# A change to a kernel

A Trainium2 kernel in Tile. Each change is traced through the code before it is run; then its result is given, and at the end why.

## The inputs

From the reference program:

~~~python
kernel_name = 'mk_adj_resnorm_d2_adj_256_610800'
def setup_inputs(seed: int = 0):
    np.random.seed(seed)
    _w = jnp.asarray
    def _rec_inputs():
        import jax
        import jax.numpy as jnp
        _gk = jax.random.key(seed)
        x = -0.0005207 + 1.001 * jax.random.normal(jax.random.fold_in(_gk, 1), (8, 2048, 256), jnp.float32)
        _a = jax.random.bernoulli(jax.random.fold_in(_gk, 2), 0.0078125, (2048, 2048))
        _a = jnp.logical_or(_a, jnp.swapaxes(_a, -1, -2))
        _a = jnp.logical_or(_a, jnp.eye(2048, dtype=bool))
        adj = _a.astype(jnp.int32)
        return x, adj
    x, adj = _rec_inputs()
    def _L0_gnn_setup():
        import jax, jax.numpy as jnp
        import numpy as np
        import math
        CHUNK = 256
        NUM_HEADS = 4
        EPS = 1e-05
        key = jax.random.key(seed)
        ks = jax.random.split(key, 12)
        B, N, F = (4, 2048, 256)
        x = jax.random.normal(ks[0], (B, N, F), dtype=jnp.float32)
        adj_matrix = jax.random.randint(ks[1], (N, N), 0, 2, dtype=jnp.int32)
        s = 1.0 / math.sqrt(F)
        Wq = jax.random.normal(ks[2], (F, F), dtype=jnp.float32) * s
        bq = jnp.zeros((F,), dtype=jnp.float32)
        Wk = jax.random.normal(ks[3], (F, F), dtype=jnp.float32) * s
        bk = jnp.zeros((F,), dtype=jnp.float32)
        Wv = jax.random.normal(ks[4], (F, F), dtype=jnp.float32) * s
        bv = jnp.zeros((F,), dtype=jnp.float32)
        Wo = jax.random.normal(ks[5], (F, F), dtype=jnp.float32) * s
        bo = jnp.zeros((F,), dtype=jnp.float32)
        gamma = jnp.ones((F,), dtype=jnp.float32)
        beta = jnp.zeros((F,), dtype=jnp.float32)
        return {'x': x, 'adj_matrix': adj_matrix, 'Wq': Wq, 'bq': bq, 'Wk': Wk, 'bk': bk, 'Wv': Wv, 'bv': bv, 'Wo': Wo, 'bo': bo, 'gamma': gamma, 'beta': beta}
    _L0_gnn_all = _L0_gnn_setup()
    _L0_gnn_in = {k: v for k, v in _L0_gnn_all.items() if k in ('Wq', 'bq', 'Wk', 'bk', 'Wv', 'bv', 'Wo', 'bo', 'gamma', 'beta', )}
    del _L0_gnn_all
    def _L1_gnn_setup():
        import jax, jax.numpy as jnp
        import numpy as np
        B, N, IN_F = (8, 1024, 256)
        N_H, D_F = (4, 64)
        NEG_SLOPE = 0.2
        key = jax.random.key(seed)
        k1, k2, k3, k4 = jax.random.split(key, 4)
        h = jax.random.normal(k1, (B, N, IN_F), dtype=jnp.float32)
        adj = jax.random.randint(k2, (N, N), 0, 2, dtype=jnp.int32)
        W = jax.random.normal(k3, (IN_F, N_H * D_F), dtype=jnp.float32) * IN_F ** (-0.5)
        a = jax.random.normal(k4, (N_H, 2 * D_F), dtype=jnp.float32) * D_F ** (-0.5)
        return {'h': h, 'adj': adj, 'W': W, 'a': a}
    _L1_gnn_all = _L1_gnn_setup()
    _L1_gnn_in = {k: v for k, v in _L1_gnn_all.items() if k in ('W', 'a', )}
    del _L1_gnn_all
    return {
        "x": x,
        "adj": adj,
        "L0_gnn_Wq": _L0_gnn_in["Wq"],
        "L0_gnn_bq": _L0_gnn_in["bq"],
        "L0_gnn_Wk": _L0_gnn_in["Wk"],
        "L0_gnn_bk": _L0_gnn_in["bk"],
        "L0_gnn_Wv": _L0_gnn_in["Wv"],
        "L0_gnn_bv": _L0_gnn_in["bv"],
        "L0_gnn_Wo": _L0_gnn_in["Wo"],
        "L0_gnn_bo": _L0_gnn_in["bo"],
        "L0_gnn_gamma": _L0_gnn_in["gamma"],
        "L0_gnn_beta": _L0_gnn_in["beta"],
        "L1_gnn_W": _L1_gnn_in["W"],
        "L1_gnn_a": _L1_gnn_in["a"],
    }
~~~

## The kernel

This version passes the check below. Parts that the changes do not touch are left out, as marked.

~~~python
from contextlib import ExitStack
import concourse.bass as bass
import concourse.tile as tile
from concourse import mybir
from concourse.masks import make_identity
from concourse._compat import with_exitstack
F32 = mybir.dt.float32
BF16 = mybir.dt.bfloat16
I32 = mybir.dt.int32
I8 = mybir.dt.int8
U8 = mybir.dt.uint8
AF = mybir.ActivationFunctionType
ALU = mybir.AluOpType
AX = mybir.AxisListType
P = 128
CH = 512
# ... lines 17 to 36 left out
):
    nc = tc.nc
    B, N, F = x.shape
    H, D = a_src.shape
    NT = N // P
    NCH = N // CH
    KC = F // P
    HP = H // 2
    D1 = D + 1
    EPS = 1e-5
    SLOPE = 0.2
    CHUNK = 256
    NK = N // CHUNK
    KT = CHUNK // P
    QT = CH // P
# ... lines 52 to 54 left out
    assert D == 64 and KC == HP and 2 * D == P and sum(BANKS) == NT
    SQ = 32
    QS = HP * NK
    SLOTS = NCH * QS
    UNITS = [(m, h) for m in range(len(BANKS)) for h in range(H)]
# ... lines 60 to 81 stand in the diff
                mybir.EngineType.PE,
                mybir.EngineType.Activation,
                mybir.EngineType.DVE,
                mybir.EngineType.Pool,
                mybir.EngineType.SP,
            }
# ... lines 88 to 96 stand in the diff
    vaug = big.tile([P, NT, H, D1], F32, tag="vaug", name="vaug")
    clipD = [tc.dram_tile([P, NT, CH], I8, name=f"clipD{q}") for q in range(NCH)]
    edgeD = [tc.dram_tile([P, NT, n * P], U8, name=f"edgeD{m}") for m, n in enumerate(BANKS)]
    rowD = tc.dram_tile([B, H, N], F32, name="rowD")
    x1D = tc.dram_tile([B, N, F], F32, name="x1D")
    ctxD = tc.dram_tile([B, N, F], F32, name="ctxD")
# ... lines 103 to 106 left out
    def weights(ap, name):
        t = consts.tile([P, KC, F], F32, tag=name, name=name)
        nc.scalar.dma_start(out=t, in_=ap.rearrange("(c p) f -> p c f", p=P))
        return t
    def column(ap, name):
        t = consts.tile([P, KC], F32, tag=name, name=name)
        nc.scalar.dma_start(out=t, in_=ap.rearrange("(c p) -> p c", p=P))
        return t
    def row(ap, name):
        t = consts.tile([P, F], F32, tag=name, name=name)
# ... lines 117 to 121 left out
    wq_sb = weights(wqT, "wq_sb")
    bq_sb = column(bq, "bq_sb")
# ... lines 124 to 128 left out
    w1_sb = consts.tile([P, KC, F + 2 * H], F32, tag="w1_sb", name="w1_sb")
    nc.scalar.dma_start(out=w1_sb[:, :, :F], in_=w1.rearrange("(c p) f -> p c f", p=P))
    nhalf = consts.tile([P, QT], F32, tag="nhalf", name="nhalf")
    nc.gpsimd.memset(nhalf, -0.5)
    nc.gpsimd.memset(vaug[:, :, :, D:D1], 1.0)
    aa = []
    for a in (a_src, a_dst):
        a_sb = small.tile([P, F], F32, tag="acc", name="a_sb")
        nc.scalar.dma_start(out=a_sb, in_=a.rearrange("h d -> (h d)").partition_broadcast(P))
        aa.append(a_sb)
    def finish_constants():
        for k, a_sb in enumerate(aa):
            for c in range(KC):
                wa = small.tile([P, F], F32, tag="ee", name="wa")
                nc.vector.tensor_mul(wa, w1_sb[:, c, :F], a_sb)
                nc.vector.tensor_reduce(
                    w1_sb[:, c, F + k * H : F + (k + 1) * H],
                    wa.rearrange("p (h d) -> p h d", h=H),
# ... lines 147 to 153 stand in the diff
                lhsT=bv_sb[:, c : c + 1].to_broadcast([P, P]),
                rhs=wo_sb[:, c, :],
                start=(c == 0),
                stop=(c == KC - 1),
            )
        nc.vector.scalar_tensor_tensor(
# ... lines 160 to 165 stand in the diff
            outgoing.pop(0)()
    class Masks:
        def __init__(self):
            self.pieces = [
                (QT * q + u, m) for q in range(NCH) for m in range(len(BANKS)) for u in range(QT)
            ]
            self.raw, self.bits, self.done = [], [], []
            self.next = 0
        def step(self):
            send()
            if self.next < len(self.pieces):
                t, m = self.pieces[self.next]
                n, j0 = BANKS[m], FIRST[m]
                araw = ep.tile([P, WIDE * P], I32, tag="e", name="araw")
                nc.sync.dma_start(
                    out=araw[:, : n * P], in_=adj[t * P : (t + 1) * P, j0 * P : (j0 + n) * P]
                )
                self.raw.append((t, m, araw))
                self.next += 1
            if self.bits:
                t, m, ab = self.bits.pop(0)
                self.turn(t, m, ab)
            if len(self.raw) > 2 or (self.raw and self.next == len(self.pieces)):
                t, m, araw = self.raw.pop(0)
                w = BANKS[m] * P
                ab = small.tile([P, WIDE * P], BF16, tag="hh", name="ab")
                nc.vector.tensor_scalar(ab[:, :w], araw[:, :w], 0, None, ALU.not_equal)
                self.bits.append((t, m, ab))
        def left(self):
# ... lines 195 to 201 stand in the diff
            nc.vector.tensor_scalar(clip[:, :n], pm[:, :n], 2 * CLIP, -CLIP, ALU.mult, ALU.add)
            edge = small.tile([P, WIDE, P], U8, tag="hp", name="edge")
            nc.scalar.copy(edge[:, :n], pm[:, :n])
            q, u = t // QT, t % QT
            mi = max(k for k in range(len(BANKS)) if FIRST[k] <= t)
            at = (t - FIRST[mi]) * P
            def stores():
                nc.sync.dma_start(
                    out=clipD[q][:, j0 : j0 + n, u * P : (u + 1) * P], in_=clip[:, :n]
                )
                nc.sync.dma_start(out=edgeD[mi][:, j0 : j0 + n, at : at + P], in_=edge[:, :n])
            outgoing.append(stores)
    def by_node(dram, b, g):
        return dram[b, g * CH : (g + 1) * CH, :].rearrange("(t p) f -> p t f", p=P)
    def load_x(b, g, name):
        t = blocks.tile([P, QT, F], F32, tag="xb", name=name)
        nc.sync.dma_start(out=t, in_=by_node(x, b, g))
        return t
    def load_squares(dst, src):
        for c in range(src.shape[1] // P):
# ... lines 222 to 228 left out
        t = blocks.tile([P, KC, CH], F32, tag="xb", name=name)
        load_squares(t, dram[b, g * CH : (g + 1) * CH, :])
        return t
    def turned(t, name):
        dst = blocks.tile([P, KC, CH], F32, tag="xT", name=name)
        nc.vector.transpose(dst.rearrange("p c n -> p (c n)"), t.rearrange("p c n -> p (c n)"))
        return dst
    def transposed(src, name, copy=nc.scalar.copy):
        dst = blocks.tile([P, KC, CH], F32, tag="xT", name=name)
        pt = two_banks([P, KC, CH], "pt")
        for c in range(KC):
            for k in range(QT):
                nc.tensor.transpose(
                    pt[:, c, k * P : (k + 1) * P], src[:, k, c * P : (c + 1) * P], identf
                )
        copy(dst, pt)
        return dst
    def project(b, g):
        cols = slice(g * CH, (g + 1) * CH)
        st = {}
        def load():
            st["x"] = load_turned(x, b, g, "xp") if b else load_x(b, g, "xp")
        def turn():
            if b:
# ... lines 253 to 268 stand in the diff
                        stop=(kc == KC - 1),
# ... lines 270 to 276 stand in the diff
            for u in range(QT):
                for kc in range(KC):
                    nc.tensor.matmul(
                        pv[:, u, :],
                        lhsT=st["xT"][:, kc, u * P : (u + 1) * P],
                        rhs=wv_sb[:, kc, :],
                        start=(kc == 0),
                        stop=(kc == KC - 1),
                    )
            nc.scalar.copy(
                vaug[:, QT * g : QT * (g + 1), :, :D],
                pv.rearrange("p t (h d) -> p t h d", h=H),
            )
        return [
            load,
# ... lines 292 to 298 stand in the diff
    def load_slab(s):
        q, hp, c = where[s]
# ... lines 301 to 309 stand in the diff
            t = KT * c + u
            ps = two_banks([P, 2, CH], "ps")
            for k in range(2):
                rows = slice(k * D, (k + 1) * D)
                nc.tensor.matmul(
                    ps[:, k, :],
                    lhsT=kT[rows, hp, t * P : (t + 1) * P],
                    rhs=qT[rows, hp, cols],
                    start=True,
# ... lines 319 to 324 stand in the diff
            nc.vector.scalar_tensor_tensor(
                pr,
                pss[u],
                -CLIP,
                slab[:, u, :].unsqueeze(1).to_broadcast([P, 2, CH]),
# ... lines 330 to 332 left out
            probs[s].append(pr)
    def exps(s, u):
        pr = probs[s][u]
        nc.scalar.activation(pr, pr, AF.Exp, scale=0.125)
    def product(s, k, alone):
        q, hp, c = where[s]
        if k == 0:
            raws[s] = small.tile([P, 2, QT, D1], F32, tag="raw", name="raw")
        pool, tag = (psL, "psL") if alone and k else (psC, "psC")
        pc = pool.tile([P, QT, D1], F32, tag=tag, name="pc")
        for i in range(QT):
            for u in range(KT):
                for z in range(2):
                    nc.tensor.matmul(
                        pc[z * D : (z + 1) * D, i, :],
                        lhsT=probs[s][u][:, k, i * P + z * D : i * P + (z + 1) * D],
                        rhs=vaug[:, KT * c + u, 2 * hp + k, :],
                        start=(u == 0),
                        stop=(u == KT - 1),
                    )
        nc.scalar.copy(raws[s][:, k], pc)
    def normalize(s):
        q, hp, c = where[s]
        raw = raws.pop(s)
        del probs[s]
        rd = small.tile([P, 2, QT, 1], F32, tag="rd", name="rd")
        nc.vector.reciprocal(rd, raw[:, :, :, D:D1])
        if c == 0:
            accs[q, hp] = small.tile([P, QT, 2, D], F32, tag="acc", name="acc")
        accv = accs[q, hp].rearrange("p t k d -> p k t d")
        part = accv
        if c:
            part = small.tile([P, 2, QT, D], F32, tag="part", name="part", bufs=1)
        nc.gpsimd.tensor_mul(part, raw[:, :, :, :D], rd.to_broadcast([P, 2, QT, D]))
        if c:
            nc.gpsimd.tensor_add(accv, accv, part)
    sums = {}
    def send_context(b, q, hp):
        acc = accs.pop((q, hp))
        cols = slice(hp * P, (hp + 1) * P)
        nc.scalar.dma_start(
            out=by_node(ctxD, b, q)[:, :, cols], in_=acc.rearrange("p t k d -> p t (k d)")
        )
    def load_context(b, q, hp):
        t = small.tile([P, 1, CH], F32, tag="ctx", name="ctx", bufs=1)
        load_squares(t, ctxD[b, q * CH : (q + 1) * CH, hp * P : (hp + 1) * P])
        sums[q, hp] = t
    def turn_context(q, hp):
# ... lines 381 to 387 stand in the diff
            )
        nc.scalar.copy(qT[:, hp, q * CH : (q + 1) * CH], pt)
    class Norm:
        def __init__(self, src, name):
            self.src, self.name = src, name
            self.mv = small.tile([P, QT, 2], F32, tag="mv", name="mv_" + name)
        def stats(self, ks):
            sts = []
            for k in ks:
                st = small.tile([P, 6], F32, tag="st", name="st_" + self.name, bufs=4)
                nc.vector.bn_stats(st, self.src[:, k, :])
                sts.append(st)
            for k, st in zip(ks, sts):
                nc.vector.bn_aggr(self.mv[:, k, :], st)
            if ks[-1] == QT - 1:
                self.rs = small.tile([P, QT], F32, tag="rs", name="rs_" + self.name)
                self.off = small.tile([P, QT], F32, tag="off", name="off_" + self.name)
                nc.vector.tensor_scalar(self.rs, self.mv[:, :, 1], EPS, None, ALU.add)
                nc.vector.tensor_scalar(self.off, self.mv[:, :, 0], -1.0, None, ALU.mult)
                nc.gpsimd.tensor_tensor(self.rs, self.rs, nhalf, ALU.pow)
                nc.gpsimd.tensor_mul(self.off, self.off, self.rs)
        def apply(self, dst):
            for k in range(QT):
                nc.scalar.activation(
                    dst[:, k, :],
                    self.src[:, k, :],
                    AF.Identity,
                    bias=self.off[:, k : k + 1],
                    scale=self.rs[:, k : k + 1],
                )
    class Between:
# ... lines 419 to 425 stand in the diff
        def shift(self):
            row = beta_sb.unsqueeze(1).to_broadcast([P, QT, F])
            nc.vector.tensor_add(self.r, self.r, row)
        def output(self, us):
            n = len(us)
# ... lines 431 to 437 stand in the diff
                    nc.tensor.matmul(
                        po[:, k, :],
                        lhsT=qT[:, c, t * P : (t + 1) * P],
                        rhs=wo_sb[:, c, :],
                        start=(c == 0),
                        stop=(c == KC - 1),
                    )
            self.po = po
        def add(self, us):
            here = slice(us[0], us[0] + len(us))
            nc.vector.tensor_add(self.y[:, here, :], self.po, self.r[:, here, :])
            if us[0] == 0:
                self.a = Norm(self.y, "a")
        def scale(self):
            row = gamma_sb.unsqueeze(1).to_broadcast([P, QT, F])
# ... lines 453 to 456 left out
        def finish(self):
            self.b2.apply(self.y)
            nc.scalar.dma_start(out=by_node(x1D, self.b, self.g), in_=self.y)
        def load(self):
            self.t = load_turned(x1D, self.b, self.g, "x1t")
        def turn(self):
            self.x1T = turned(self.t, "x1T")
        def turn_all(self):
            self.x1T = transposed(self.y, "x1T")
# ... lines 466 to 472 stand in the diff
                for c in range(KC):
                    nc.tensor.matmul(
                        pw[:, k, : F + 2 * H],
                        lhsT=self.x1T[:, c, u * P : (u + 1) * P],
                        rhs=w1_sb[:, c, :],
                        start=(c == 0),
                        stop=(c == KC - 1),
                    )
            nc.scalar.copy(
                self.waug[:, t : t + n, :, :D],
                pw[:, :, :F].rearrange("p k (h d) -> p k h d", h=H),
            )
# ... lines 485 to 513 stand in the diff
        topb = top.unsqueeze(2).to_broadcast([P, H, NT])
        ed = small.tile([P, H, NT], F32, tag="ed", name="ed", bufs=1)
        gd = small.tile([P, H, NT], F32, tag="gd", name="gd")
# ... lines 517 to 528 stand in the diff
                rhs=identf[:H, :H],
                start=True,
                stop=True,
            )
            nc.vector.tensor_copy(top, pb[:, :H])
            nc.vector.tensor_add(s, s, topb)
            nc.vector.tensor_scalar(s, s, FAR, None, ALU.min)
            nc.scalar.activation(s, s, AF.Exp, scale=1.0 - SLOPE)
            nc.vector.tensor_sub(d, d, topb)
            nc.vector.tensor_scalar(d, d, -FAR, None, ALU.max)
# ... lines 539 to 545 stand in the diff
            nc.scalar.dma_start(out=rowD[b].rearrange("h (t p) -> (h t) p", p=P), in_=flat)
            nc.gpsimd.tensor_copy(waug[:, :, :, D], ed.rearrange("p h t -> p t h"))
            for h in range(H):
                nc.gpsimd.tensor_mul(
                    waug[:, :, h, :D],
                    waug[:, :, h, :D],
                    ed[:, h, :].unsqueeze(2).to_broadcast([P, NT, D]),
                )
        return gd, [most, spread, rows]
    class Layer1:
        def __init__(self, b, gd, waug):
# ... lines 557 to 559 left out
            self.tail = []
# ... lines 561 to 563 left out
        def load_row(self, n):
            if n < len(UNITS):
                m, h = UNITS[n]
                srow = small.tile([P, WIDE * P], F32, tag="srow", name="srow")
# ... lines 568 to 572 left out
        def load_edge(self, k):
            n, jg = k // (NT // JG), k % (NT // JG)
            if n < len(UNITS):
                m, _ = UNITS[n]
# ... lines 577 to 582 left out
        def make(self):
# ... lines 584 to 604 left out
        def use(self):
            k = self.used
            n, j = k // NT, k % NT
            m, h = UNITS[n]
            if j == 0:
                self.pa = psL.tile([P, CH], F32, tag="psL", name="pa")
            e = self.e.pop(k)
            for i in range(BANKS[m]):
                for z in range(2):
                    nc.tensor.matmul(
                        self.pa[z * D : (z + 1) * D, i * D1 : (i + 1) * D1],
                        lhsT=e[:, i * P + z * D : i * P + (z + 1) * D],
                        rhs=self.waug[:, j, h, :],
                        start=(j == 0 and i == 0),
                        stop=(j == NT - 1 and i == BANKS[m] - 1),
                        skip_group_check=True,
                    )
# ... lines 622 to 627 stand in the diff
                    self.tail.pop(0)
# ... lines 629 to 647 stand in the diff
                ee,
                1.0,
                hp,
# ... lines 651 to 656 stand in the diff
                self.make()
                self.use()
    class Close:
        def __init__(self, b, g):
            self.b, self.g = b, g
            self.h = h1[:, QT * g : QT * (g + 1), :]
            self.x = blocks.tile([P, QT, F], F32, tag="xb", name="x1g")
            nc.sync.dma_start(out=self.x, in_=by_node(x1D, b, g))
        def add(self):
# ... lines 666 to 674 stand in the diff
        def do(self, s, beside=True, behind=True):
            for g, step in self.table.get(s, ()):
                if step == "load" and behind:
                    self.of[g] = Close(self.b, g)
                elif step == "finish" and behind:
                    self.of[g].finish()
                elif step == "add" and beside:
                    self.of[g].add()
                elif step == "stats" and beside:
                    self.of[g].n.stats((0, 1, 2, 3))
    masks = Masks()
    groups = [project(0, g) for g in range(NCH)]
    groups[0][0]()
    groups[1][0]()
    for _ in range(2):
        masks.step()
    groups[0][1]()
    for g in range(NCH):
        _, _, keys, values, queries = groups[g]
        keys()
        masks.step()
        values()
        masks.step()
        if g + 1 < NCH:
            groups[g + 1][1]()
        if g + 2 < NCH:
# ... lines 701 to 706 stand in the diff
        -1: [(0, "load")],
# ... lines 708 to 715 stand in the diff
        10: [(2, "finish")],
        11: [(3, "add")],
        12: [(3, "stats")],
        13: [(3, "finish")],
    }
    CLOSING_ALONE = {
        -1: [(0, "load"), (1, "load")],
# ... lines 723 to 730 stand in the diff
        10: [(2, "finish")],
        11: [(3, "finish")],
    }
    ENDING = {
        25: [(0, "load")],
        28: [(0, "add")],
        29: [(0, "stats")],
        31: [(0, "finish")],
        46: [(1, "load")],
        49: [(1, "add")],
        50: [(1, "stats")],
        52: [(1, "finish")],
        SLOTS - 1: [(2, "load"), (3, "load")],
        SLOTS: [(2, "add"), (2, "stats"), (3, "add"), (3, "stats"), (2, "finish"), (3, "finish")],
    }
    lower = None
    for b in range(B):
# ... lines 748 to 825 stand in the diff
        def ctx():
            context(NCH - 1, 1)
        steps = [
            lambda: group.bias(),
            lambda: group.output(every),
            lambda: group.add(every),
            lambda: (group.shift(), group.a.stats(every)),
            lambda: group.a.apply(group.y),
            lambda: (group.scale(), group.again(), group.b2.stats(every)),
            lambda: group.finish(),
            lambda: group.turn_all(),
            lambda: group.values((0, 1)),
            lambda: group.values((2, 3)),
        ]
# ... lines 840 to 858 stand in the diff
            piece()
        send()
        lower = Layer1(b, gd, waug)
    closing, ending = Closing(B - 2, CLOSING_ALONE), Closing(B - 1, ENDING)
    closing.do(-1)
    for _ in range(STEP):
        lower.make()
    for s in range(SLOTS + 1):
        send()
        if s < SLOTS:
            lower.step()
        else:
            lower.rest(4)
        closing.do(s)
        ending.do(s)
    send()
def kernel(**inputs):
# ... lines 876 to 880 left out
    D = pick("L1_gnn_a").shape[1] // 2
# ... lines 882 to 911 left out
~~~

## The check

Each version is built for the chip and then run in the instruction-level simulator with its race detector on. The run must end, and the outputs must be finite and agree with the reference within bounds. A version can fail by a data race, a semaphore race, a deadlock, NaN or inf, wrong values, a read of memory that it has not written, or a refusal by the build. The simulator fills memory that was never written with NaN and refuses most reads of bytes that still belong to an earlier tile. Tile gives a tile its slot at its first write; tiles of one tag take their slots in the order in which the code first writes them, while other ready work may be reordered; a deadlock over slots is found when the kernel is built. The race detector takes semaphore waits and drains, with what follows from them, as order. Queue order serves between TensorE's matmuls and transposes, except in the row-tile case below; on another engine it does not order a compute instruction's write after an earlier compute instruction's read, whatever the distance. It also counts as data races, when nothing orders them, two engines on one PSUM bank and 32-partition quadrant, reads included; two matmuls from different row tiles of one tiling mode into one bank and quadrant; and two Pool instructions in which different Q7 cores both read or both write the same 16 partitions, the cores being counted from each operand's start partition. A wait on an engine's compute instruction covers its earlier compute instructions. Most reads of SBUF or PSUM bytes last written under another tensor's name are refused, padding included.

## Change 1, to the kernel above

~~~diff
--- before.py
+++ after.py
@@ -60,22 +60,23 @@
     FIRST = [sum(BANKS[:m]) for m in range(len(BANKS))]
     TILES = len(UNITS) * NT
     STEP = TILES // SLOTS
-    LATE = 14
+    LATE = 16
     WIDE = max(BANKS)
-    JG = 4
-    assert TILES == STEP * SLOTS and NT % JG == 0
+    JG = 2
+    PART = 2
+    assert TILES == STEP * SLOTS == 3 * PART * SLOTS // 2 and NT % JG == 0
+    assert LATE * STEP % NT == 0 and LATE % 2 == 0
     consts = ctx.enter_context(tc.tile_pool(name="consts", bufs=1))
     big = ctx.enter_context(tc.tile_pool(name="big", bufs=1))
-    prp = ctx.enter_context(tc.tile_pool(name="prp", bufs=4))
+    prp = ctx.enter_context(tc.tile_pool(name="prp", bufs=6))
     ep = ctx.enter_context(tc.tile_pool(name="ep", bufs=4))
     slabs = ctx.enter_context(tc.tile_pool(name="slabs", bufs=4))
-    edges = ctx.enter_context(tc.tile_pool(name="edges", bufs=3))
+    edges = ctx.enter_context(tc.tile_pool(name="edges", bufs=4))
     blocks = ctx.enter_context(tc.tile_pool(name="blocks", bufs=2))
     small = ctx.enter_context(tc.tile_pool(name="small", bufs=2))
     psA = ctx.enter_context(tc.tile_pool(name="psA", bufs=1, space=bass.MemoryType.PSUM))
     psC = ctx.enter_context(tc.tile_pool(name="psC", bufs=1, space=bass.MemoryType.PSUM))
-    psL = ctx.enter_context(tc.tile_pool(name="psL", bufs=2, space=bass.MemoryType.PSUM))
-    psM = ctx.enter_context(tc.tile_pool(name="psM", bufs=1, space=bass.MemoryType.PSUM))
+    psL = ctx.enter_context(tc.tile_pool(name="psL", bufs=1, space=bass.MemoryType.PSUM))
     ctx.enter_context(
         tc.manual_schedule(
             engines={
@@ -88,9 +89,9 @@
         )
     )
     turn_of = [0]
-    def two_banks(shape, name):
-        turn_of[0] ^= 1
-        return psA.tile(shape, F32, tag=f"psA{turn_of[0]}", name=name)
+    def two_banks(shape, name, dtype=F32):
+        turn_of[0] = (turn_of[0] + 1) % 3
+        return psA.tile(shape, dtype, tag=f"psA{turn_of[0]}", name=name)
     qT = big.tile([P, KC, N], F32, tag="qT", name="qT")
     kT = big.tile([P, KC, N], F32, tag="kT", name="kT")
     h1 = big.tile([P, NT, F], F32, tag="h1", name="h1")
@@ -147,7 +148,7 @@
                     AX.X,
                     ALU.add,
                 )
-        pb0 = psM.tile([P, CH], F32, tag="psM", name="pb0")
+        pb0 = two_banks([P, CH], "pb0")
         for c in range(KC):
             nc.tensor.matmul(
                 pb0[:, :F],
@@ -160,6 +161,7 @@
             bo_sb, pb0[:, :F], float(NK), bo_sb, op0=ALU.mult, op1=ALU.add
         )
         nc.vector.tensor_sub(beta_sb, beta_sb, bo_sb)
+    every = tuple(range(QT))
     outgoing = []
     def send():
         while outgoing:
@@ -195,7 +197,7 @@
             return self.next < len(self.pieces) or self.raw or self.bits
         def turn(self, t, m, ab):
             n, j0 = BANKS[m], FIRST[m]
-            pm = psL.tile([P, WIDE, P], BF16, tag="psL", name="pm")
+            pm = two_banks([P, WIDE, P], "pm", BF16)
             for k in range(n):
                 nc.tensor.transpose(pm[:, k, :], ab[:, k * P : (k + 1) * P], identb)
             clip = small.tile([P, WIDE, P], I8, tag="ee", name="clip")
@@ -253,16 +255,12 @@
                 st["xT"] = turned(st["x"], "xT")
             else:
                 st["xT"] = transposed(st["x"], "xT", nc.vector.tensor_copy)
-        def linear(dst, w, bias, apart=False):
-            if apart:
-                pps = [psL.tile([P, CH], F32, tag="psL", name="pp") for _ in range(KC)]
-            else:
-                pp = two_banks([P, KC, CH], "pp")
-                pps = [pp[:, c, :] for c in range(KC)]
+        def linear(dst, w, bias):
+            pp = two_banks([P, KC, CH], "pp")
             for c in range(KC):
                 for kc in range(KC):
                     nc.tensor.matmul(
-                        pps[c],
+                        pp[:, c, :],
                         lhsT=w[:, kc, c * P : (c + 1) * P],
                         rhs=st["xT"][:, kc, :],
                         start=(kc == 0),
@@ -270,7 +268,7 @@
                     )
             for c in range(KC):
                 nc.scalar.activation(
-                    dst[:, c, cols], pps[c], AF.Identity, bias=bias[:, c : c + 1]
+                    dst[:, c, cols], pp[:, c, :], AF.Identity, bias=bias[:, c : c + 1]
                 )
         def values():
             pv = two_banks([P, QT, F], "pv")
@@ -292,7 +290,7 @@
             turn,
             lambda: linear(kT, wk_sb, bk_sb),
             values,
-            lambda: linear(qT, wq_sb, bq_sb, b > 0 and g == NCH - 1),
+            lambda: linear(qT, wq_sb, bq_sb),
         ]
     where = [(s // QS, s % QS // NK, s % NK) for s in range(SLOTS)]
     slab_of, probs, raws, accs = {}, {}, {}, {}
@@ -301,9 +299,9 @@
         slab = slabs.tile([P, KT, CH], I8, tag="slab", name="slab")
         nc.sync.dma_start(out=slab, in_=clipD[q][:, KT * c : KT * (c + 1), :])
         slab_of[s] = slab
+    scored = {}
     def scores(s):
         q, hp, c = where[s]
-        slab = slab_of.pop(s)
         cols = slice(q * CH, (q + 1) * CH)
         pss = []
         for u in range(KT):
@@ -319,6 +317,9 @@
                     stop=True,
                 )
             pss.append(ps)
+        scored[s] = pss
+    def clip(s):
+        pss, slab = scored.pop(s), slab_of.pop(s)
         probs[s] = []
         for u in range(KT):
             pr = prp.tile([P, 2, CH], F32, tag="pr", name="pr")
@@ -381,7 +382,7 @@
         nc.vector.transpose(qT[:, hp, q * CH : (q + 1) * CH], sums.pop((q, hp))[:, 0, :])
     def context(q, hp):
         acc = accs.pop((q, hp))
-        pt = psM.tile([P, CH], F32, tag="psM", name="pt")
+        pt = two_banks([P, CH], "pt")
         for i in range(QT):
             nc.tensor.transpose(
                 pt[:, i * P : (i + 1) * P], acc[:, i].rearrange("p k d -> p (k d)"), identf
@@ -419,7 +420,7 @@
         def __init__(self, b, g, sd, waug):
             self.b, self.g, self.sd, self.waug = b, g, sd, waug
             self.r = load_x(b, g, "xg")
-            self.y = blocks.tile([P, QT, F], F32, tag="y", name="y")
+            self.y = blocks.tile([P, QT, F], F32, tag="y", name="y", bufs=1)
         def bias(self):
             row = bo_sb.unsqueeze(1).to_broadcast([P, QT, F])
             nc.vector.tensor_add(self.r, self.r, row)
@@ -431,7 +432,7 @@
             if n == QT:
                 po = two_banks([P, QT, F], "po")
             else:
-                po = psM.tile([P, 2, F], F32, tag="psM", name="po")
+                po = two_banks([P, 2, F], "po")
             for k, u in enumerate(us):
                 t = QT * self.g + u
                 for c in range(KC):
@@ -466,7 +467,7 @@
         def values(self, us):
             n, t = len(us), QT * self.g + us[0]
             if n == 1:
-                pw = psM.tile([P, 1, CH], F32, tag="psM", name="pw")
+                pw = two_banks([P, 1, CH], "pw")
             else:
                 pw = two_banks([P, 2, CH], "pw")
             for k, u in enumerate(us):
@@ -485,29 +486,24 @@
             nc.scalar.copy(
                 self.sd[:, :, t : t + n], pw[:, :, F : F + 2 * H].rearrange("p k x -> p x k")
             )
-    AHEAD = {12: lambda o: o.load()}
+    FIRST_OF = {4: lambda o: o.add(every)}
     BESIDE = {
         1: [lambda o: o.bias()],
-        4: [lambda o: o.add((0, 1))],
-        5: [lambda o: o.add((2, 3)), lambda o: o.a.stats((0, 1))],
+        5: [lambda o: o.a.stats((0, 1))],
         6: [lambda o: o.a.stats((2, 3)), lambda o: o.shift()],
         8: [lambda o: o.scale()],
         9: [lambda o: o.again(), lambda o: o.b2.stats((0, 1))],
         10: [lambda o: o.b2.stats((2, 3))],
-        14: [lambda o: o.turn()],
+        15: [lambda o: o.turn()],
     }
     BEHIND = {
-        3: lambda o: o.output((0, 1)),
-        4: lambda o: o.output((2, 3)),
+        3: lambda o: o.output(every),
         7: lambda o: o.a.apply(o.y),
         11: lambda o: o.finish(),
-        14: lambda o: o.values((0,)),
-        15: lambda o: o.values((1,)),
+        13: lambda o: o.load(),
+        15: lambda o: o.values((0, 1)),
     }
-    BESIDE_0 = {i: steps for i, steps in BESIDE.items() if i != 14} | {15: BESIDE[14]}
-    BEHIND_0 = {i: step for i, step in BEHIND.items() if i != 14} | {15: BEHIND[14]}
-    AFTER_0 = {i: lambda o, i=i: o.values((i + 1,)) for i in range(3)}
-    AFTER = {0: lambda o: o.values((2,)), 1: lambda o: o.values((3,))}
+    AFTER = {1: lambda o: o.values((2, 3))}
     def factors(b, sd, waug):
         s, d = sd[:, :H, :], sd[:, H:, :]
         top = small.tile([P, H], F32, tag="top", name="top")
@@ -517,12 +513,12 @@
         st = {}
         def most():
             nc.vector.tensor_reduce(top, d, AX.X, ALU.max)
-            pt = psM.tile([P, CH], F32, tag="psM", name="pt")
+            pt = two_banks([P, CH], "pt")
             nc.tensor.transpose(pt[:H, :P], top, identf)
             st["most"] = small.tile([H, 1], F32, tag="most", name="most")
             nc.vector.tensor_reduce(st["most"], pt[:H, :P], AX.X, ALU.max)
         def spread():
-            pb = psM.tile([P, CH], F32, tag="psM", name="pb")
+            pb = two_banks([P, CH], "pb")
             nc.tensor.matmul(
                 pb[:, :H],
                 lhsT=st["most"].to_broadcast([H, P]),
@@ -539,7 +535,7 @@
             nc.scalar.activation(ed, d, AF.Exp)
             nc.scalar.activation(gd, d, AF.Exp, scale=SLOPE - 1.0)
         def rows():
-            pr = psM.tile([P, CH], F32, tag="psM", name="pr1")
+            pr = two_banks([P, CH], "pr1")
             nc.tensor.transpose(pr[: H * NT, :P], s.rearrange("p h t -> p (h t)"), identf)
             flat = small.tile([H * NT, P], F32, tag="flat", name="flat", bufs=1)
             nc.scalar.copy(flat, pr[: H * NT, :P])
@@ -622,6 +618,7 @@
             self.used += 1
             if j == NT - 1:
                 self.tail.append(self.close(n, self.pa))
+                next(self.tail[-1])
         def rest(self, steps):
             for _ in range(steps):
                 if self.tail and next(self.tail[0], None) is None:
@@ -629,19 +626,20 @@
         def close(self, u, pa):
             m, h = UNITS[u]
             n = BANKS[m]
-            pav = pa[:, : n * D1].rearrange("p (k d) -> p k d", k=n)
+            hh = small.tile([P, n, D1], F32, tag="hh", name="hh")
+            nc.scalar.copy(hh, pa[:, : n * D1].rearrange("p (k d) -> p k d", k=n))
+            yield 1
             dn = small.tile([P, n, 1], F32, tag="dn", name="dn")
-            nc.vector.tensor_scalar(dn, pav[:, :, D:D1], 1e-30, None, ALU.max)
+            nc.vector.tensor_scalar(dn, hh[:, :, D:D1], 1e-30, None, ALU.max)
             nc.vector.reciprocal(dn, dn)
             yield 1
-            hh = small.tile([P, n, D], F32, tag="hh", name="hh")
             for k in range(n):
-                nc.scalar.activation(hh[:, k, :], pav[:, k, :D], AF.Copy, scale=dn[:, k, :])
+                nc.scalar.activation(hh[:, k, :D], hh[:, k, :D], AF.Copy, scale=dn[:, k, :])
             yield 1
             ee = small.tile([P, n, D], F32, tag="ee", name="ee")
-            nc.scalar.activation(ee, hh, AF.Exp)
+            nc.scalar.activation(ee, hh[:, :, :D], AF.Exp)
             hp = small.tile([P, n, D], F32, tag="hp", name="hp")
-            nc.scalar.activation(hp, hh, AF.Relu)
+            nc.scalar.activation(hp, hh[:, :, :D], AF.Relu)
             yield 1
             nc.vector.scalar_tensor_tensor(
                 h1[:, FIRST[m] : FIRST[m] + n, h * D : (h + 1) * D],
@@ -651,6 +649,15 @@
                 op0=ALU.min,
                 op1=ALU.add,
             )
+        def part(self, ahead):
+            self.rest(1)
+            for k in range(max(ahead, 1)):
+                if k < ahead:
+                    for _ in range(PART):
+                        self.make()
+                if k == 0:
+                    for _ in range(PART):
+                        self.use()
         def step(self):
             self.rest(1)
             for _ in range(STEP):
@@ -666,9 +673,10 @@
             nc.vector.tensor_add(self.h, self.h, self.x)
             self.n = Norm(self.h, "c")
         def finish(self):
-            o = blocks.tile([P, QT, F], F32, tag="y", name="o")
-            self.n.apply(o)
-            outgoing.append(lambda: nc.sync.dma_start(out=by_node(out, self.b, self.g), in_=o))
+            self.n.apply(self.x)
+            outgoing.append(
+                lambda: nc.sync.dma_start(out=by_node(out, self.b, self.g), in_=self.x)
+            )
     class Closing:
         def __init__(self, b, table):
             self.b, self.table, self.of = b, table, {}
@@ -701,6 +709,8 @@
             groups[g + 2][0]()
         queries()
         masks.step()
+        if g in (1, 2):
+            masks.step()
         if g == 1:
             finish_constants()
     CLOSING = {
@@ -708,8 +718,8 @@
         0: [(0, "add"), (1, "load")],
         1: [(0, "stats")],
         2: [(0, "finish")],
-        3: [(1, "add"), (2, "load")],
-        4: [(1, "stats")],
+        3: [(1, "add")],
+        4: [(1, "stats"), (2, "load")],
         5: [(1, "finish")],
         7: [(2, "add"), (3, "load")],
         8: [(2, "stats")],
@@ -723,8 +733,9 @@
         1: [(0, "add")],
         2: [(0, "stats"), (1, "add")],
         3: [(1, "stats")],
-        4: [(0, "finish"), (2, "load")],
-        5: [(1, "finish"), (3, "load")],
+        4: [(0, "finish")],
+        5: [(1, "finish"), (2, "load")],
+        6: [(3, "load")],
         7: [(2, "add")],
         8: [(2, "stats"), (3, "add")],
         9: [(3, "stats")],
@@ -748,78 +759,106 @@
         waug = blocks.tile([P, NT, H, D1], F32, tag="waug", name="waug")
         sd = small.tile([P, 2 * H, NT], F32, tag="sd", name="sd", bufs=1)
         if b == 0:
-            for s in range(3):
+            for s in range(4):
                 load_slab(s)
-            scores(0)
-            for u in range(KT):
-                exps(0, u)
+            for s in range(2):
+                scores(s)
+                clip(s)
+                for u in range(KT):
+                    exps(s, u)
         if lower:
-            for _ in range(STEP):
+            for _ in range(PART):
                 lower.make()
         closing = Closing(b - 2, CLOSING) if b > 1 else None
         if closing:
             closing.do(-1)
         group = None
-        beside, behind, after = (BESIDE, BEHIND, AFTER) if b else (BESIDE_0, BEHIND_0, AFTER_0)
-        for s in range(SLOTS):
+        for s in range(0, SLOTS, 2):
             q, hp, c = where[s]
             i = s % QS
+            more = s + 2 < SLOTS
+            alone = not lower or (b + 1 == B and s >= SLOTS - LATE)
             send()
-            if s + 3 < SLOTS:
-                load_slab(s + 3)
+            for k in (4, 5):
+                if s + k < SLOTS:
+                    load_slab(s + k)
             if i == 0:
                 before = group
                 group = Between(b, q - 1, sd, waug) if q else None
+            if s == SLOTS - 4 and b + 1 < B:
+                turns = [project(b + 1, g) for g in range(NCH)]
+                turns[0].pop(0)()
+            if s:
+                normalize(s - 1)
+            if group and i in FIRST_OF:
+                FIRST_OF[i](group)
+            def others(s):
+                i = s % QS
+                if i == 3 and q:
+                    turn_context(q - 1, 1)
+                if i == QS // 2 + 3:
+                    turn_context(q, 0)
+                if group:
+                    for step in BESIDE.get(i, ()):
+                        step(group)
+                elif closing:
+                    closing.do(s, behind=False)
+            def layer1(ahead):
+                if not lower:
+                    if ahead and masks.left():
+                        masks.step()
+                elif not alone:
+                    lower.part(ahead)
+            if more:
+                scores(s + 2)
+                scores(s + 3)
+                clip(s + 2)
+            elif b + 1 < B:
+                turns[0].pop(0)()
+            others(s)
+            product(s, 0, alone)
+            if more:
+                for u in range(KT):
+                    exps(s + 2, u)
+            layer1(2)
+            product(s, 1, alone)
+            if i == 0 and q:
+                send_context(b, q - 1, 1)
+            if i == QS // 2:
+                send_context(b, q, 0)
+            if not lower:
+                normalize(s)
+                if more:
+                    clip(s + 3)
+                others(s + 1)
+            layer1(0)
+            if lower:
+                normalize(s)
+                if more:
+                    clip(s + 3)
+                others(s + 1)
+            product(s + 1, 0, alone)
+            if more:
+                for u in range(KT):
+                    exps(s + 3, u)
+            layer1(1)
+            product(s + 1, 1, alone)
+            for i in (i, i + 1):
+                if before and i in AFTER:
+                    AFTER[i](before)
+                if group and i in BEHIND:
+                    BEHIND[i](group)
+                elif closing and not q:
+                    closing.do(s - s % QS + i, beside=False)
             if i == 1 and q:
                 load_context(b, q - 1, 1)
             if i == QS // 2 + 1:
                 load_context(b, q, 0)
-            if group and i in AHEAD:
-                AHEAD[i](group)
-            if s == SLOTS - 3 and b + 1 < B:
-                turns = [project(b + 1, g) for g in range(NCH)]
-                turns[0].pop(0)()
-            if s:
-                normalize(s - 1)
-            if s + 1 < SLOTS:
-                scores(s + 1)
-            if s == SLOTS - 1 and b + 1 < B:
-                turns[0].pop(0)()
-            if i == 3 and q:
-                turn_context(q - 1, 1)
-            if i == QS // 2 + 3:
-                turn_context(q, 0)
-            if group:
-                for step in beside.get(i, ()):
-                    step(group)
-            elif closing:
-                closing.do(s, behind=False)
-            product(s, 0, not lower)
-            if s + 1 < SLOTS:
-                for u in range(KT):
-                    exps(s + 1, u)
-            if lower:
-                if b + 1 < B or s < SLOTS - LATE:
-                    lower.step()
-            elif masks.left():
-                masks.step()
-            product(s, 1, not lower)
-            if before and i in after:
-                after[i](before)
-            if i == 0 and q:
-                send_context(b, q - 1, 1)
-            if i == QS // 2:
-                send_context(b, q, 0)
-            if group and i in behind:
-                behind[i](group)
-            elif closing and not q:
-                closing.do(s, beside=False)
         normalize(SLOTS - 1)
         send()
         before = group
         gd, fs = factors(b, sd, waug)
         group = None
-        every = tuple(range(QT))
         def begin():
             nonlocal group
             group = Between(b, NCH - 1, sd, waug)
@@ -840,19 +879,19 @@
         if b + 1 < B:
             (k0, v0, q0), (l1, t1, k1, v1, q1), (l2, t2, k2, v2, q2), (l3, t3, k3, v3, q3) = turns
             rest = [lambda: lower.rest(1)] if lower else []
-            first = [] if b else [lambda: before.values((1,))]
-            order = [begin, *rest, l1, *rest, *first, lambda: before.values((2, 3))]
-            order += [*rest, ctx, *rest, k0]
+            order = [begin, *rest, l1, *rest, lambda: before.values((2, 3)), *rest, ctx, *rest, k0]
             order += [steps[0], t1, steps[1], v0, steps[2], steps[3], l2, k1, steps[4], q0]
             order += [steps[5], v1, t2, l3, steps[6], q1, steps[7], k2, steps[8], steps[9], t3, v2]
-            order += [lambda: [load_slab(s) for s in range(3)], fs[0], q2, fs[1], k3, fs[2], v3]
-            order += [lambda: scores(0), q3, lambda: [exps(0, u) for u in range(KT)]]
+            order += [lambda: [load_slab(s) for s in range(4)], fs[0], q2, fs[1], k3, fs[2], v3]
+            order += [lambda: scores(0), lambda: clip(0), q3]
+            order += [lambda: [exps(0, u) for u in range(KT)], lambda: scores(1), lambda: clip(1)]
+            order += [lambda: [exps(1, u) for u in range(KT)]]
         else:
             step = lower.step
             order = [begin, lambda: before.values((2, 3)), steps[0], step, ctx, step, steps[1], step]
             order += [steps[2], step, steps[3], step, steps[4], step, steps[5], step, steps[6], step]
             order += [steps[7], step, steps[8], step, steps[9], step, fs[0], step, fs[1], step, fs[2]]
-            order += [step, lambda: lower.rest(4)]
+            order += [step, step, step, lambda: lower.rest(4)]
             assert sum(p is step for p in order) == LATE
         for piece in order:
             send()
~~~

### Trace

1. Hunks in order.
- Constants: LATE 16, JG 2, PART 2, new asserts; prp 4→6 slots, edges 3→4, psL 2→1, psM removed.
- `two_banks` rotates over three tags and takes a dtype. pb0, pm, pt, po, pw, pb and pr1 move to it.
- Two mask steps are added. `linear` loses `apart`. `clip(s)` is split from `scores(s)`.
- y gets bufs=1; step tables change. `close` first copies PSUM to hh.
- `part` is new. `Close.finish` writes into self.x. CLOSING loads move.
- The slot loop runs in pairs. Tail orders change.

2. Constants. QS=2*8=16, SLOTS=64, TILES=12*16=192, STEP=3. The assert gives 3*2*64/2=192. LATE*STEP=48, a multiple of 16. Steps in the last order: 3+5+5+3=16=LATE. The asserts hold.

3. PSUM. Three tags of two banks, plus psC 1 and psL 1, make 8. pm in BF16 is at most one bank inside a two-bank slot. Its transpose output has unit step and even 128-element runs, which is legal.

4. Does SBUF fit? Taking WIDE=6, where seven tiles per bank is the maximum:
- big: 16384*3+16640=65792.
- consts: about 14272, taking the hidden ones as four weights, three columns, three rows and two identities.
- prp 24576, ep 12288, slabs 4096, edges 6144.
- blocks: 8192+8192+4096+33280=53760.
- small: about 30144.
- Sum: 211072 against about 208 KiB.

The change itself adds 8192-4096-3072+64=1088 bytes. Lines of `make` are left out, so the total is an estimate. About 1.8 KB stays free.

5. Is there a slot cycle in the pair? `scores(s + 2)` takes tags A and B; `scores(s + 3)` takes C and A again, before `clip(s + 2)` is written. PE waits at the fourth tile for DVE's first clip. That clip reads tile one, already written. It needs a pr slot: live pr are s and s+1 (4), so two of six are free after `product(s-1,1)`, earlier on PE. DVE work ahead of it is `normalize(s - 1)` and `add(every)`, both fed by earlier PE and ACT work. DVE never waits on a later PE instruction, so no cycle closes with in-order engines. It would close only for a builder that schedules in one global order, and the stated rule lets other ready work proceed.

6. `clip(s + 3)` takes its pr after both products of s, so 4+2=6. Batch 0 adds pm between: tile 5 takes B, freed by `clip(s + 2)`; the second pm takes C, after `clip(s + 3)`. Both are read at once. po is written at the end of pair 2 and read by `FIRST_OF` at pair 4 before the scores.

7. Slabs. At the top of pair s, s+2 and s+3 are unread and s+4, s+5 are loaded: four of four. First pair: 0 and 1 are already clipped. Last pairs are guarded by `s + k < SLOTS`.

8. Is clipD written before it is read? There are 2+12+2=16 steps before the loop. Step n turns piece n-4 (from zero), so 0..12 are turned and 0..11 sent, all of q=0. Each pair adds two. At s=12, pieces up to 24 are sent and q=1 needs 23; at s=28, 40 against 35; at s=44 all 48 are out. edgeD is complete before Layer1(0).

9. Layer 1 counts. `part(2)` makes 2, uses 2, makes 2; `part(0)` uses 2; `part(1)` makes 2, uses 2. Starting 2 ahead, live e peaks at 4 of 4, with six uses a pair. Last batch: 24 pairs give 144 uses = 9 whole units, so pa is closed before `product(..., alone)` takes the one psL slot at s=48. The 16 steps supply the last 48 uses, the final pc having been copied out first.

10. `close`: `next(self.tail[-1])` emits the hh copy on ACT directly after the unit's last matmul, so the next pa waits only for emitted work. Four pieces remain: dn, scaling, Exp/Relu, h1. `rest(4)` or the four `*rest` entries finish them. hh column D is written by the copy before dn reads it. The in-place scaling leaves that column alone. Edge prefetch depth lies in lines left out; fewer bytes per group and one more slot are all that shows.

11. h1 against closing. Unit 0 reaches 16 uses in pair 4; its h1 write comes in the last part of pair 6. `finish` of group 1 is emitted at the end of pair 4. Unit 0 touches at most rows 0..6, groups 0 and 1. Groups 2 and 3 finish by slot 13, far before unit 4 closes. In the alone table the write is at s=9, finish(1) at 5.

12. xb with x kept for the output. CLOSING: x0's store is sent at the top of pair 4 and (2,load) is emitted at its end; x1's store at pair 6, (3,load) at its end. SP therefore never holds a load ahead of the store that frees it. CLOSING_ALONE: finish 0 at 4, sent at 5, load 2 at 5; finish 1 at 5, sent at 6, load 3 at 6. ENDING: x0 and x1 are sent long before slot 63.
x itself is last read by `add`, before `n.apply(self.x)`; Tile orders the two.

13. Loop variable. `for i in (i, i + 1)` leaves i at s%QS+1, so `i == 1` and `i == QS // 2 + 1` hit in pairs 0 and 8, after the matching `send_context`. `turn_context` follows at 3 and 11. qT columns overwritten at 11 for hp 0 were last read by scores of earlier slots. The renamed `clip` does not clash: in `turn` it is local.

14. Between chain: load at 13 follows finish at 11; turn (15) is emitted before `values((0, 1))`; (2,3) comes at AFTER 1 or in the tail. xb at s=60..63 holds xp and x1t; xT holds project 0 and x1T, the latter freed before t1. y is next written at slot 4 or in the tail, long after its store. Tail: scores(0) follows k3 and q0, and scores(1) reuses tags already clipped.

15. Row tiles: k=0 and k=1 score halves go to different banks, and any new tenant of a slot waits for the last reader. Raw has two slots and at most two live.

16. Weighing: no fault follows from the printed lines. The riskiest access is the fourth score tile written into tag A; `clip(s + 2)` on DVE, which needs nothing later from PE, closes it. Remaining doubt lies in the builder's handling of that forward release and the SBUF margin. The forecast is a pass.

Verdict before the run: it passes the check (chance of passing: 77 in 100).

### Result

The version passed the check. It also gave the right result on a Trainium2 chip.

## Why change 1 passed

A near version deadlocked:

~~~text
DeadlockException: Deadlock detected!
Tile x1g_12729 (needed by I-12730, InstDMACopy from kernel.py::668) is waiting for a slot of tag 'xb' of pool 'blocks' (bufs=2); all of that tag's slots are held by x1g_12298, x1g_12517.
Tile ps_12981 (needed by I-12982, InstMatmult from kernel.py::312) is waiting for a slot of tag 'psA0' of pool 'psA' (bufs=1); all of that tag's slots are held by ps_12972.
If the tiles on a line above must be live at the same time, raise bufs= for their tag or give some of them another tag.
  line 941, in kernel: with tile.TileContext(nc) as tc:
~~~

From that version to this one:

~~~diff
--- before.py
+++ after.py
@@ -652,8 +652,11 @@
         def part(self, ahead):
             self.rest(1)
-            for _ in range(ahead):
-                self.make()
-            for _ in range(PART):
-                self.use()
+            for k in range(max(ahead, 1)):
+                if k < ahead:
+                    for _ in range(PART):
+                        self.make()
+                if k == 0:
+                    for _ in range(PART):
+                        self.use()
         def step(self):
             self.rest(1)
@@ -707,4 +710,6 @@
         queries()
         masks.step()
+        if g in (1, 2):
+            masks.step()
         if g == 1:
             finish_constants()
@@ -714,6 +719,6 @@
         1: [(0, "stats")],
         2: [(0, "finish")],
-        3: [(1, "add"), (2, "load")],
-        4: [(1, "stats")],
+        3: [(1, "add")],
+        4: [(1, "stats"), (2, "load")],
         5: [(1, "finish")],
         7: [(2, "add"), (3, "load")],
@@ -729,6 +734,7 @@
         2: [(0, "stats"), (1, "add")],
         3: [(1, "stats")],
-        4: [(0, "finish"), (2, "load")],
-        5: [(1, "finish"), (3, "load")],
+        4: [(0, "finish")],
+        5: [(1, "finish"), (2, "load")],
+        6: [(3, "load")],
         7: [(2, "add")],
         8: [(2, "stats"), (3, "add")],
@@ -803,5 +809,5 @@
                         masks.step()
                 elif not alone:
-                    lower.part(ahead * PART)
+                    lower.part(ahead)
             if more:
                 scores(s + 2)
~~~

`Close.finish` now runs `self.n.apply(self.x)` and queues its store in `outgoing`. The `xb` slot is therefore held until a later `send()` issues that store on SP. With `bufs=2`, group 2's load needs group 0's slot. It is also an SP DMA, so it must be issued after the store.

The passing table has `4: [(1, "stats"), (2, "load")]`. `(0, "finish")` falls in pair 2, `send()` opens pair 4, and the load comes at that pair's end.

The near version had `3: [(1, "add"), (2, "load")]`. Finish and load then both fell at the end of pair 2, with no `send()` between them. The message shows this: x1g_12729 waits for `xb`, held by x1g_12298 and x1g_12517, likely groups 0 and 1. The `ps` wait is likely a consequence: slab loads queue behind the blocked load, `clip` lacks its slab, and the psA0 tile stays held. Since `ps` tiles come only from `scores`, the pair loop's table is the one hit.

The near `CLOSING_ALONE` had the same order in `4: [(0, "finish"), (2, "load")]`; not run that far. Before the change, `o` lived in tag `y`, so no store held `xb`. The rule comes from the code's SP order together with the slot message.

The trace in hindsight. The forecast was right. Step 12 decided it: "SP therefore never holds a load ahead of the store that frees it". Recounted, this holds in both tables: the stores go out at the top of pairs 4 and 6, the loads at their ends; alone, the stores go at s=5 and 6, each before the load of that slot.

The counts in steps 8, 9 and 11 hold on recount: pieces 0..12 turned before the loop, an `e` peak of 4, and the h1 write in pair 6.

Step 4 rested on a guess, "Taking WIDE=6", and on hidden constants; the build settles that the kernel fits. Step 10 left the edge prefetch to omitted lines. The pass also settles step 5's doubt about the fourth score tile.

To carry over. When a tile becomes the source of a store that is queued for a later `send()`, check for each table entry that the store is issued before the load that reuses its slot on the same DMA queue. Entries merged into one pair can lose the `send()` that stood between them.
